# A change to a kernel

A Trainium2 kernel in raw Bass. Each change is traced through the code before it is run; then its result is given, and at the end why.

## The inputs

From the reference program:

~~~python
kernel_name = 'mk_adaln_attn_ffn_d1_seqx_r8_0cfcb1'
~~~

The reference program's inputs, by name, type and shape:

~~~text
x: float32 [8, 128, 128]
cond_1024: float32 [8, 128]
L0_cond_Wx: float32 [128, 128]
L0_cond_Wh: float32 [128, 128]
L0_cond_b: float32 [128]
L0_attn_latent_w: float32 [128, 36]
L0_attn_latent_b: float32 [36]
L0_attn_Wd_w: float32 [16, 128, 36]
L0_attn_Wd_b: float32 [16, 36]
L0_attn_out_w: float32 [576, 128]
L0_attn_out_b: float32 [128]
L0_cond2_conv_b: float32 [128]
L0_cond2_Wp: float32 [128, 128]
L0_cond2_bp: float32 [128]
L0_cond2_Ws: float32 [128, 64]
L0_cond2_bs: float32 [64]
L0_cond2_A_log: float32 [64]
L0_cond2_dt_log: float32 [64]
L0_cond2_Wo: float32 [64, 128]
L0_cond2_bo: float32 [128]
L0_ffn_Wqkv: float32 [6, 128, 3072]
L0_ffn_q_scale: float32 [6, 64]
L0_ffn_k_scale: float32 [6, 64]
L0_ffn_Wo: float32 [6, 1024, 128]
L0_ffn_ln_g: float32 [6, 128]
L0_ffn_ln_b: float32 [6, 128]
L0_ffn_W1: float32 [6, 128, 682]
L0_ffn_b1: float32 [6, 682]
L0_ffn_W2: float32 [6, 341, 128]
L0_ffn_b2: float32 [6, 128]
~~~

## The kernel

This version passes the check below. Parts that the changes do not touch are left out, as marked.

~~~python
from contextlib import ExitStack
import concourse.bass as bass
import numpy as np
from concourse import mybir
ALU = mybir.AluOpType
ACT = mybir.ActivationFunctionType
AX_X = mybir.AxisListType.X
F32 = mybir.dt.float32
BF16 = mybir.dt.bfloat16
F32R = mybir.dt.float32r
I32 = mybir.dt.int32
P = 128
NB = 8
T = 128
D = 128
MASKED = -1e30
AH, AL = 16, 36
ODD = 64
SN = 64
DEPTH, FH, FD, WIN = 6, 16, 64, 32
INNER = FH * FD
# ... lines 22 to 24 left out
UNITS = DEPTH * NB
PV_CUTS = [(0, 6), (6, 11), (11, 16)]
BANK = 512
TANH_CLAMP = 7.99881172180175781
TANH_SMALL = 0.0004
TANH_N = (-2.76076847742355e-16, 2.00018790482477e-13, -8.60467152213735e-11, 5.12229709037114e-08,
# ... lines 31 to 40 stand in the diff
def constants():
    half = np.arange(0, FD, 2, dtype=np.float32)
    inv_freq = (1.0 / 10000.0 ** (half / FD)).astype(np.float32)
    t = np.arange(T, dtype=np.float32)
    freqs = t[:, None] * inv_freq[None, :]
    base = ((half + 0.4 * FD) / (1.4 * FD)).astype(np.float32)
    power = (t - T // 2) / np.float32(WIN // 2)
    scale = (base[None, :] ** power[:, None]).astype(np.float32)
    cos, sin = np.cos(freqs), np.sin(freqs)
    rot = [np.concatenate(a, 1) for a in (
        (cos * scale, cos * scale), (sin * scale, -sin * scale),
        (cos / scale, cos / scale), (sin / scale, -sin / scale))]
# ... lines 53 to 63 left out
def parts_of(c, mask):
    c = np.float32(c)
    upper = (c.view(np.int32) & np.int32(mask)).view(np.float32)
# ... lines 67 to 69 left out
def program(nc, A, out):
    ctx = ExitStack()
    with ctx:
        def sb(name, shape, dt=F32):
            return ctx.enter_context(nc.sbuf_tensor(name, shape, dt))
        def sem(name):
            return ctx.enter_context(nc.semaphore(name))
        bank = ctx.enter_context(nc.psum_tensor("bank", [P, 8, BANK], F32))
        eye = sb("eye", [P, P])
        upto = sb("upto", [P, P])
# ... lines 80 to 86 left out
        wh = sb("wh", [D, D])
# ... lines 88 to 106 left out
        o_w = sb("o_w", [P, 2, INNER // P, D])
# ... lines 108 to 124 left out
        att = sb("att", [P, INNER])
        attT = sb("attT", [P, 8, T])
# ... lines 127 to 145 left out
        sq = sb("sq", [P, 2, BANK])
# ... lines 147 to 167 left out
        w_part = sb("w_part", [P, 2, 2, D], F32R)
        part = sb("part", [P, 2, 2, NB])
        xw = sb("xw", [P, NB])
        sum_h = sb("sum_h", [P, NB])
        sum_x = sb("sum_x", [P, NB])
        pre = sb("pre", [P, NB])
        offset = sb("offset", [P, 2])
# ... lines 175 to 185 stand in the diff
        z_both = sb("z_both", [P, 2 * NB, 2])
        z_part = sb("z_part", [P, 2 * NB, 2])
        q_keep = sb("q_keep", [P, NB, Q_TERMS])
        q_seq = sb("q_seq", [P, NB, Q_TERMS])
        q_trace = sb("q_trace", [P, NB, Q_TERMS])
        h_now = q_trace[:, :, Q_TERMS - 1]
        den_part = sb("den_part", [P, NB, 2])
        q_tmp = sb("q_tmp", [P, 9, NB])
        diag = [tile[:] for tile in diag_tiles]
        tri = [tile[:] for tile in (qT, kT)]
        guess = [tile[:, 0:NB * (D + 1)].rearrange("p (n k) -> p n k", k=D + 1)
                 for tile in (w1[:].rearrange("p a n -> p (a n)"), b1[:].rearrange("p a n -> p (a n)"))]
# ... lines 198 to 204 stand in the diff
        in_gate = sem("in_gate")
        in_const = sem("in_const")
        in_w = sem("in_w")
        stored = sem("stored")
        pool_up = sem("pool_up")
        ones_ready = sem("ones_ready")
# ... lines 211 to 218 left out
        rnn_op = sem("rnn_op")
        h_ready = sem("h_ready")
        split_done = [sem("split_h"), sem("split_x")]
        diag_upper_h = sem("diag_upper_h")
        diag_half_h = sem("diag_half_h")
        diag_lower_h = sem("diag_lower_h")
        diag_x_ready = sem("diag_x_ready")
        tri_h_first = sem("tri_h_first")
        tri_h_second = sem("tri_h_second")
        tri_x = sem("tri_x")
        x_scanned = sem("x_scanned")
        sum_ready = [sem("sum_h"), sem("sum_x")]
        h_static = sem("h_static")
        guessed = [sem("guessed_h"), sem("guessed_x")]
        diff_ready = [sem("diff_h"), sem("diff_x")]
        rest_ready = [sem("rest_h"), sem("rest_x")]
        rest_placed = [sem("rest_placed_h"), sem("rest_placed_x")]
        sum_placed = [sem("sum_placed_h"), sem("sum_placed_x")]
# ... lines 237 to 322 left out
        def value(eng, x):
            return x if isinstance(x, int) else eng.snap(x)
# ... lines 325 to 334 left out
        def _(sp):
            sp.dma_start(x_tok[:], A["x"].rearrange("b t c -> t b c")).then_inc(in_x, 16)
            sp.dma_start(eye[:], A["eye"]).then_inc(in_x, 16)
            sp.dma_start(cond[:], A["cond_1024"]).then_inc(in_x, 16)
            sp.dma_start(upto[:], A["upto"]).then_inc(in_x, 16)
            sp.dma_start(wx[:], A["L0_cond_Wx"]).then_inc(in_rnn, 16)
            sp.dma_start(wh[:], A["L0_cond_Wh"]).then_inc(in_rnn, 16)
# ... lines 342 to 352 left out
            for at in (0, ODD):
                sp.dma_start(latw[:, at:at + AL], A["L0_attn_latent_w"]).then_inc(in_att, 16)
                sp.dma_start(latb[at:at + AL, :], column("L0_attn_latent_b")).then_inc(in_att, 16)
                sp.dma_start(wd[:, :, at:at + AL],
                             A["L0_attn_Wd_w"].rearrange("(j o) c l -> o c j l", o=2)[at // ODD]).then_inc(in_att, 16)
# ... lines 358 to 369 left out
            for src, dst in (("L0_ffn_ln_g", ln_g), ("L0_ffn_ln_b", ln_b)):
                sp.dma_start(dst[:], A[src].rearrange("l c -> c l"), allow_slow_non_contiguous=True).then_inc(in_gate, 16)
            def load_layer(layer, half):
                def row(name):
                    return A[name][bass.ds(layer, 1)]
                for dst, src in (
# ... lines 376 to 381 left out
                    (b2[:, half], row("L0_ffn_b2").to_broadcast([P, D])),
                ):
                    sp.dma_start(dst, src).then_inc(in_w, 16)
            sp.wait_ge(h_ready, T + 1)
            sp.wait_ge(rest_placed[1], 2 * T + 2)
            sp.wait_ge(sum_placed[1], 2 * T + 2)
# ... lines 388 to 390 left out
            for layer in range(2, DEPTH):
                sp.wait_ge(in_w, LAYER_LOADS * layer)
                sp.wait_ge(x_ready, NB * layer)
                load_layer(layer, layer % 2)
            sp.wait_ge(fin_ready, 1)
            sp.dma_start(out.rearrange("b t c -> t b c"), o_fin[:]).then_inc(stored, 16)
# ... lines 397 to 427 stand in the diff
            pool.memset(wd[:], 0.0)
            pool.memset(latw[:], 0.0)
            pool.memset(wdb[:], 0.0)
            pool.memset(latb[:], 0.0)
            pool.memset(kv_aug[:], 1.0).then_inc(pool_up, 1)
            pool.wait_ge(in_const, IN_CONST)
            pool.tensor_copy(masks[:], masks32[:])
            pool.wait_ge(in_x, 64)
            pool.tensor_copy(eye16[:], eye[:])
# ... lines 437 to 451 left out
            def triangle(n, src, half, done):
                rows = slice(4 * half, 4 * half + 4)
                pool.tensor_tensor(tri[n][:, rows, :], upto[:].unsqueeze(1).to_broadcast([P, 4, D]),
                                   src[:, rows].unsqueeze(2).to_broadcast([P, 4, D]), ALU.mult).then_inc(done, 1)
            def difference_x(counts):
                for half in range(2):
                    rows = slice(4 * half, 4 * half + 4)
                    pool.wait_ge(guessed[1], counts[half])
                    pool.tensor_tensor(diff[1][:, rows, :], guess[1][:, rows, 0:D], guess[1][:, rows, 1:],
                                       ALU.subtract).then_inc(diff_ready[1], 1)
            def place_sums(n, counts):
                for half in range(2):
                    rows = slice(4 * half, 4 * half + 4)
                    first, second = (guess[n][:, rows, 1:].rearrange("p n (i c) -> p n i c", c=2)[:, :, :, odd]
                                     for odd in range(2))
                    pool.wait_ge(guessed[n], counts[half])
                    pool.tensor_tensor(adds[n][1][:, rows, :, 0], first,
                                       offset[:, 0:1].unsqueeze(2).to_broadcast([P, 4, PAIRS]), ALU.add)
                    pool.tensor_scalar(adds[n][0][:, rows, :, 1], first, -1.0, OFFSET, ALU.mult, ALU.add)
                    pool.tensor_scalar(adds[n][0][:, rows, :, 2], second, 1.0, -OFFSET, ALU.mult, ALU.add)
                    ins = pool.tensor_scalar(adds[n][1][:, rows, :, 2], second, -1.0, OFFSET, ALU.mult, ALU.add)
                    ins.then_inc(sum_placed[n], 1)
# ... lines 474 to 479 left out
            pool.wait_ge(w_split, 2)
            difference_x((1, 2))
            place_sums(1, (1, 2))
            with pool.Fori(0, T) as t:
                this, two = value(pool, t + 1), value(pool, 2 * t)
# ... lines 485 to 490 stand in the diff
                pool.tensor_copy(hT[:, bass.ds(t, 1), :].rearrange("p a n -> p (a n)"), h_now).then_inc(h_ready, 1)
                place_sums(0, counts[0:2])
                pool.wait_ge(rest_ready[1], counts[1])
                difference_x(counts[2:4])
                pool.wait_ge(x_scanned, this)
                place_sums(1, counts[2:4])
            pool.wait_ge(h_static, T + 1)
            pool.tensor_copy(hT[:, T, :], h_now).then_inc(h_ready, 1)
            pool.wait_ge(in_att, IN_ATT)
            pool.wait_ge(xT_pe, 2)
            pool.tensor_tensor(x_tok[:], x_tok[:], outb[:].unsqueeze(1).to_broadcast([P, NB, D]),
                               ALU.add).then_inc(pool_up, 1)
            def keep(i, par, new, mid, old, ahead):
                if mid:
                    pool.wait_ge(a_x1, value(pool, i))
                    pool.tensor_copy(one(X1, value(pool, i - 1)), x1s[:, 1 - par, :]).then_inc(a_kept, 1)
            slots(pool, NB, 3, keep)
            def slot(i, par, new, score, mid, old, ahead):
                def link(ins, semaphore, count):
                    ins.then_inc(semaphore, 1)
                    pool.wait_ge(semaphore, count)
                i = value(pool, i)
                def chunk(c):
# ... lines 514 to 518 left out
                    pool.tensor_tensor(o, c_, s_[:, :, ::-1, :], ALU.add).then_inc(rot_sum, 1)
# ... lines 520 to 526 left out
                    pool.tensor_tensor(heads_of(qk[:, c, :], 8), heads_of(qk[:, c, :], 8),
                                       rs[:, c, :].unsqueeze(2).to_broadcast([P, 8, FD]),
                                       ALU.mult).then_inc(qk_ready, 1)
                def norm():
                    half = place(pool, i - 2)[2]
                    pool.wait_ge(var_ready, i - 1)
                    link(pool.tensor_tensor(rstd[:, 0:1], mv[:, 1:2], eps[:], ALU.add), ln_link, i - 1)
                    pool.tensor_tensor(rstd[:, 1:2], rstd[:, 0:1], halfs[:, 0:1], ALU.pow).then_inc(rstd_ready, 1)
                    pool.tensor_tensor(xmb[:, par, :], xm[:, par, :], one(b2, half), ALU.add).then_inc(xmb_ready, 1)
                if new:
                    twelve = value(pool, 12 * i)
                    four = value(pool, 4 * i)
                    for c in range(4):
                        chunk(c)
                if mid:
                    norm()
            slots(pool, UNITS, 4, slot)
        @block.scalar
        def _(act):
            act.wait_ge(xT_pe, 2)
# ... lines 547 to 552 stand in the diff
                        ins = act.activation(diag[1][:, d, m, :], eye[:], ACT.Copy, scale=part[:, 1, d, m:m + 1])
                ins.then_inc(diag_x_ready, 1)
            def take_sums(n, counts):
                for half in range(2):
                    act.wait_ge(sum_ready[n], counts[half])
                    act.activation(guess[n][:, 4 * half:4 * half + 4, 1:],
# ... lines 559 to 568 stand in the diff
            act.wait_ge(rnn_const, 2)
            act.wait_ge(split_done[1], 1)
            diagonals_x(0)
            take_sums(1, (1, 2))
            diagonals_x(1)
            place_rests(1, (1, 2))
# ... lines 575 to 590 stand in the diff
                i = value(act, i)
                four = value(act, 4 * i)
                two = value(act, 2 * i)
                def exp(n, sub):
                    act.wait_ge(a_sub, sub)
                    act.activation(prob[:, 1024 * n:1024 * n + 1024], prob[:, 1024 * n:1024 * n + 1024], ACT.Exp,
                                   scale=float(D // AH) ** -0.5).then_inc(a_exp, 1)
# ... lines 598 to 600 left out
                if new:
                    act.wait_ge(a_kv, i + 1)
                    act.activation(kvT[:, par, :], bank[0:ODD + AL, 7, 0:T], ACT.Identity, bias=latb[:],
                                   scale=1.0).then_inc(a_kvT, 1)
# ... lines 605 to 620 left out
                if old:
# ... lines 622 to 625 left out
                    act.activation(one(gate_c, b), bank[SN:2 * SN, 0, 0:T], ACT.Tanh, bias=bpc[SN:2 * SN, :],
                                   scale=1.0).then_inc(g_pre, 1)
                if mid:
                    act.wait_ge(a_zT, two - 1)
                    act.copy(attT[:, 0:3, :], heads_of(bank[:, 4, 0:3 * T], 3, T)).then_inc(a_zTe, 1)
                    act.wait_ge(a_zT, two)
                    act.copy(attT[:, 3, :], bank[:, 5, 0:T])
                    act.copy(attT[0:64, 4, :], bank[0:64, 5, T:2 * T]).then_inc(a_zTe, 1)
# ... lines 634 to 639 left out
            act.activation(gate_e[:], gate_e[:], ACT.Exp, scale=-1.0).then_inc(g_a, 1)
# ... lines 641 to 649 left out
            def slot(i, par, new, score, mid, old, ahead):
# ... lines 651 to 653 left out
                def square(c):
                    act.wait_ge(qkv_ready, value(act, 6 * i) + (c + 1))
                    if c >= 2 or score:
                        act.wait_ge(ss_ready, four + (c - 1))
                    act.activation(sq[:, c % 2, :], bank[:, c % 2, :], ACT.Square).then_inc(sq_ready, 1)
                def values(c):
                    act.wait_ge(qkv_ready, value(act, 6 * i) + (c + 5))
                    if mid:
                        act.wait_ge(pv_ready, 3 * i - 3)
                    act.copy(v_aug[:, par, 8 * c:8 * c + 8, 0:FD], heads_of(bank[:, c, :], 8)).then_inc(v_ready, 1)
                def exp(n, sub):
                    act.wait_ge(s_sub, sub)
                    act.activation(prob[:, 1024 * n:1024 * n + 1024], prob[:, 1024 * n:1024 * n + 1024], ACT.Exp,
                                   scale=8.0).then_inc(s_exp, 1)
# ... lines 668 to 670 left out
                def turned(c):
                    act.wait_ge(qkT_ready, four + (c - 3))
                    dst = (qT, kT)[c % 2]
# ... lines 674 to 712 left out
                if mid:
                    for c in (0, 1):
                        act.wait_ge(attT_ready, two + (c - 3))
                        act.copy(attT[:, 4 * c:4 * c + 4, :], heads_of(bank[:, 4 + c, :], 4, T)).then_inc(attT_copied, 1)
# ... lines 717 to 728 left out
            act.copy(warm[:], eye[:, 0:2]).then_inc(warm_ready, 1)
# ... lines 730 to 732 left out
        def _(dve):
# ... lines 734 to 738 left out
            dve.tensor_copy(h_now, bank[:, 2, 0:NB]).then_inc(h_static, 1)
            count = [0]
            def step(ins):
                count[0] += 1
                ins.then_inc(rnn_op, 1)
                return count[0]
            def after(n):
                dve.wait_ge(rnn_op, n)
            def upper(dst, src):
                return step(dve.tensor_scalar(dst.bitcast(I32), src.bitcast(I32), UPPER, None, ALU.bitwise_and))
            def tt(dst, a, b, op):
                return step(dve.tensor_tensor(dst, a, b, op))
            def split(n, src):
                after(upper(part[:, n, 0, :], src))
# ... lines 753 to 769 stand in the diff
                dve.tensor_tensor(diff[0][:, rows, :],
                                  guess[0][:, rows, 0:D], guess[0][:, rows, 1:],
                                  ALU.subtract).then_inc(diff_ready[0], 1)
# ... lines 773 to 810 stand in the diff
                n_m = step(dve.scalar_tensor_tensor(out=mag, in0=pre[:], scalar=-1.0, in1=pre[:], op0=ALU.mult,
                                                    op1=ALU.max))
                after(n_x)
                twice = xc.unsqueeze(1).to_broadcast([P, 2, NB])
                n_z = tt(z_sq[:].rearrange("p (a n) -> p a n", a=2), twice, twice, ALU.mult)
                after(n_m)
                step(dve.tensor_scalar(big, mag, TANH_SMALL, None, ALU.is_ge))
                n_l = step(dve.tensor_scalar(low, mag, TANH_SMALL, None, ALU.is_lt))
                after(n_z)
                n_u = upper(z_part[:, :, 0], z_sq[:])
                tt(z_both[:], z_sq[:].unsqueeze(2).to_broadcast([P, 2 * NB, 2]),
                   signs[:].unsqueeze(1).to_broadcast([P, 2 * NB, 2]), ALU.mult)
                after(n_u)
# ... lines 824 to 832 stand in the diff
                n_du = upper(den_part[:, :, 0], den)
                after(n_xn)
                n_nq = step(dve.scalar_tensor_tensor(out=nq, in0=q_seq[:, :, 0], scalar=-1.0, in1=rc, op0=ALU.mult,
                                                     op1=ALU.mult))
                n_q0 = tt(q0, q_seq[:, :, 0], rc, ALU.mult)
                after(n_nq)
                n_h = upper(f_part[:, 0:NB, 0], nq)
                tt(den_part[:, :, 1], den, den_part[:, :, 0], ALU.subtract)
                after(n_h)
                n_h = tt(f_part[:, 0:NB, 1], nq, f_part[:, 0:NB, 0], ALU.subtract)
                n_b = tt(q0_big, q0, big, ALU.mult)
                after(n_h)
                products(q_seq[:, :, 1:Q_TERMS - 1].rearrange("p n (a b) -> p n a b", b=2),
                         f_part[:, 0:NB], den_part[:])
# ... lines 847 to 850 left out
                dve.tensor_tensor_scan(
                    q_trace[:].rearrange("p n k -> p (n k)"), q_keep[:].rearrange("p n k -> p (n k)"),
                    q_seq[:].rearrange("p n k -> p (n k)"), 0.0, ALU.mult, ALU.add).then_inc(h_static, 1)
# ... lines 854 to 856 left out
            for n, w in enumerate((wh, wx)):
                w_upper = diff[n][:, 0, :]
                after(upper(w_upper, w[:]))
                dve.tensor_copy(w_part[:, n, 0], w_upper)
                dve.tensor_tensor(w_part[:, n, 1], w[:], w_upper, ALU.subtract).then_inc(w_split, 1)
            dve.wait_ge(xT_sb, 2)
            split(1, xT[:, 0, :])
            open_step(1)
            dve.wait_ge(split_done[1], 1)
            def at_step(m):
                return xT[:, bass.ds(m, 1), :].rearrange("p a n -> p (a n)")
            with dve.Fori(0, T) as t:
# ... lines 869 to 891 stand in the diff
            def maxima(n, ready, done_max, done_sub, count):
                scores = bank[:, 2:4, :].rearrange("p a (h t) -> p (a h) t", t=T)
                dve.wait_ge(ready, count + 1)
                dve.tensor_reduce(mx[:, n, :], scores, AX_X, ALU.max).then_inc(done_max, 1)
                dve.wait_ge(done_max, count + 1)
                dve.tensor_tensor(prob[:, 1024 * n:1024 * n + 1024].rearrange("p (h t) -> p h t", t=T), scores,
                                  mx[:, n, :].unsqueeze(2).to_broadcast([P, 8, T]), ALU.subtract).then_inc(done_sub, 1)
            def latent(i, par, new, mid, old, ahead):
                i = value(dve, i)
                if new:
                    for c in (0, 1):
                        dve.wait_ge(a_q, 2 * i + (c + 1))
                        dve.tensor_tensor(qT[0:ODD + AL, 4 * c:4 * c + 4, :], heads_of(bank[0:ODD + AL, c, :], 4, T),
                                          wdb[:, 4 * c:4 * c + 4].unsqueeze(2).to_broadcast([ODD + AL, 4, T]),
                                          ALU.add).then_inc(a_qT, 1)
                    maxima(0, a_s, a_mx, a_sub, 2 * i)
                if mid:
                    for c in (0, 1):
# ... lines 910 to 914 left out
                        dve.tensor_tensor(att[:, 8 * c * AL:8 * (c + 1) * AL].rearrange("p (h d) -> p h d", d=AL),
                                          y[:, :, 0:AL], rd.unsqueeze(2).to_broadcast([P, 8, AL]),
                                          ALU.mult).then_inc(a_norm, 1)
                if new:
                    maxima(1, a_s, a_mx, a_sub, 2 * i + 1)
                if mid:
# ... lines 921 to 924 left out
                    dve.tensor_tensor(x1s[:, 1 - par, :], bank[:, 6, 0:D], one(x_tok, j), ALU.add).then_inc(a_x1, 1)
# ... lines 926 to 929 left out
            def link(ins):
                last[0] += 1
                ins.then_inc(g_v, 1)
# ... lines 933 to 948 left out
            for c in (0, 1):
                dve.wait_ge(g_out, c + 1)
                dve.tensor_tensor(X[:, 4 * c:4 * c + 4, :], heads_of(bank[:, c, :], 4, D),
                                  bo2[:].unsqueeze(1).to_broadcast([P, 4, D]), ALU.add).then_inc(x_ready, NB // 2)
            def slot(i, par, new, score, mid, old, ahead):
# ... lines 954 to 958 left out
                def rotate(c):
# ... lines 960 to 963 left out
                    for n, dst in ((0, rot_c), (1, rot_s)):
                        table = rope_l[:, bass.ds(layer, 1), 2 * (c % 2) + n, :]
                        ins = dve.tensor_tensor(heads_of(dst[:, c % 2, :], 8), head, table.to_broadcast([P, 8, FD]),
# ... lines 967 to 969 left out
                def normalise(c):
# ... lines 971 to 977 left out
                    dve.tensor_tensor(heads_of(att[:, a * FD:b * FD], b - a), o[:, :, 0:FD],
                                      rd.unsqueeze(2).to_broadcast([P, b - a, FD]), ALU.mult).then_inc(att_ready, 1)
# ... lines 980 to 994 left out
                if old:
                    batch_k, _, half_k = place(dve, i - 3)
                    bias = one(b1, half_k)
                    count = value(dve, 2 * i - 5)
                    dve.wait_ge(hg_ready, count)
                    dve.tensor_tensor(gate_in[:], bank[:, 7, 0:FI], bias[:, FI:2 * FI], ALU.add).then_inc(gate_ready, 1)
                    dve.wait_ge(hg_ready, count + 1)
                    dve.tensor_tensor(val[:], bank[:, 6, 0:FI], bias[:, 0:FI], ALU.add).then_inc(val_ready, 1)
                if old:
                    dve.wait_ge(val_ready, i - 2)
                    dve.wait_ge(gelu_ready, i - 2)
                    dve.tensor_tensor(hg[:], val[:], gate_g[:], ALU.mult).then_inc(mul_ready, 1)
                if mid:
                    mine = xm[:, par, :]
                    dve.wait_ge(o_ready, i - 1)
                    dve.tensor_tensor(mine, bank[:, 6, 0:D], one(X, place(dve, i - 2)[0]), ALU.add).then_inc(xm_ready, 1)
# ... lines 1011 to 1017 left out
                if old:
                    dve.wait_ge(y_ready, i - 2)
                    dve.wait_ge(xmb_ready, i - 2)
                    dve.tensor_tensor(one(X, batch_k), bank[:, 7, 0:D], xmb[:, 1 - par, :], ALU.add).then_inc(x_ready, 1)
                if mid:
                    dve.wait_ge(rstd_ready, i - 1)
                    dve.tensor_scalar(xn[:, 0:64], mine[:, 0:64], mv[:, 0:1], rstd[:, 1:2], ALU.subtract, ALU.mult)
                    dve.tensor_scalar(xn[:, 64:128], bank[:, 6, 0:64], mv[:, 0:1], rstd[:, 1:2], ALU.subtract,
                                      ALU.mult).then_inc(xn_ready, 1)
# ... lines 1027 to 1029 left out
            dve.tensor_tensor(o_fin[:], X[:], X1[:], ALU.add).then_inc(fin_ready, 1)
        @block.tensor
        def _(pe):
            pe.wait_ge(in_x, 64)
            for half in range(2):
                for b in range(4):
                    ins = pe.transpose(bank[:, half, b * T:(b + 1) * T], x_tok[:, 4 * half + b, :], eye[:])
                ins.then_inc(xT_pe, 1)
# ... lines 1038 to 1046 stand in the diff
                          tri[n][:, 4 * half:4 * half + 4, :].rearrange("p n k -> p (n k)"),
                          start=True, stop=True).then_inc(sum_ready[n], 1)
            def sums_x(counts):
# ... lines 1050 to 1086 stand in the diff
                ins.then_inc(done, 1)
            def prob_block(h):
                return 1024 * (h // 8) + 512 * (h % 2) + P * (h % 8 // 2)
            def probs_transposed(c, done):
                for m in range(4):
                    at = prob_block(4 * c + m)
                    ins = pe.transpose(bank[:, 4 + c % 2, m * T:(m + 1) * T], prob[:, at:at + P], eye[:])
                ins.then_inc(done, 1)
            def mask(which):
                for bnk in (2, 3):
                    pe.matmul(bank[:, bnk, :], eye16[:], masks[:, which, :], start=True, stop=True)
            def scores(n, q, k, width, done):
                for m in range(4):
                    for odd in (0, 1):
                        rows = slice(64 * odd, 64 * odd + width)
                        ins = pe.matmul(bank[:, 2 + odd, m * T:(m + 1) * T], q[rows, 4 * n + m, :], k(rows, 4 * n + m),
                                        start=False, stop=True, skip_group_check=True)
                ins.then_inc(done, 1)
            def latent(i, par, new, mid, old, ahead):
# ... lines 1106 to 1122 left out
                if new:
# ... lines 1124 to 1127 left out
                    for c in (0, 1):
# ... lines 1129 to 1132 left out
                        for m in range(4):
                            ins = pe.matmul(bank[0:ODD + AL, c, m * T:(m + 1) * T], wd[:, 4 * c + m, :], hb,
                                            start=True, stop=True)
                        ins.then_inc(a_q, 1)
                    pe.wait_ge(a_kvT, i + 1)
                    pe.transpose(bank[:, 7, T:T + ODD + AL], kvT[:, par, :], eye[0:ODD + AL, 0:ODD + AL]).then_inc(
# ... lines 1139 to 1144 left out
                if old:
# ... lines 1146 to 1148 left out
                    pe.transpose(bank[:, 1, 0:T], x1s[:, par, :], eye[:]).then_inc(a_x1T, 1)
# ... lines 1150 to 1152 left out
                if mid:
# ... lines 1154 to 1157 left out
                    for c in (0, 1):
                        for h in range(8):
                            ins = pe.matmul(bank[:, 6 + c, h * (AL + 1):(h + 1) * (AL + 1)], probT[:, 8 * c + h, :],
# ... lines 1161 to 1178 left out
                if mid:
                    pe.wait_ge(a_zTe, two)
                    for m in range(5):
                        rows = slice(0, P if m < 4 else 64)
                        ins = pe.matmul(bank[:, 6, 0:D], attT[rows, m, :], outw[rows, m, :], start=(m == 0), stop=(m == 4))
# ... lines 1184 to 1192 left out
            for half in range(2):
                for b in range(4):
                    ins = pe.matmul(bank[:, half, b * D:(b + 1) * D], gate_c[:, 4 * half + b, :], wo2[:],
# ... lines 1196 to 1200 left out
            def slot(i, par, new, score, mid, old, ahead):
# ... lines 1202 to 1210 left out
                def project(c):
                    at = (0, INNER, BANK, INNER + BANK, 2 * INNER, 2 * INNER + BANK)[c]
# ... lines 1213 to 1244 left out
                def values(c):
                    a, b = PV_CUTS[c]
                    pe.wait_ge(pT_copied, four + ((b + 3) // 4 - 8))
                    if c == 0:
                        if old:
                            pe.wait_ge(xnT_copied, i - 2)
                        pe.wait_ge(v_ready, two - 2)
                    if c == 1 and not first:
                        pe.wait_ge(x_ready, i + 5)
                    if c == 2:
                        pe.wait_ge(att_ready, 3 * i - 5)
                    for h in range(a, b):
                        ins = pe.matmul(bank[:, 6 + c % 2, (h - a) * (FD + 1):(h - a + 1) * (FD + 1)],
                                        probT[:, h, :], v_aug[:, par, h, :], start=True, stop=True)
                    ins.then_inc(pv_ready, 1)
# ... lines 1260 to 1272 left out
                def attention_out():
# ... lines 1274 to 1277 left out
                    for m in range(8):
                        ins = pe.matmul(bank[:, 6, 0:D], attT[:, m, :], wo_j[:, :, m, :].rearrange("p a n -> p (a n)"),
                                        start=(m == 0), stop=(m == 7))
                    ins.then_inc(o_ready, 1)
                def turn_hidden():
                    pe.wait_ge(mul_ready, i - 2)
                    for m, (a, b) in enumerate(FI_CUTS):
                        ins = pe.transpose(bank[0:b - a, 7, m * T:(m + 1) * T], hg[:, a:b], eye[:])
                    ins.then_inc(hgT_ready, 1)
                def narrow():
                    pe.wait_ge(hgT_copied, i - 2)
                    for m, (a, b) in enumerate(FI_CUTS):
                        ins = pe.matmul(bank[:, 7, 0:D], hgT[0:b - a, m, :],
# ... lines 1291 to 1374 left out
~~~

## The check

Each version is built for the chip and then run in the instruction-level simulator with its race detector on. The run must end, and the outputs must be finite and agree with the reference within bounds. A version can fail by a data race, a semaphore race, a deadlock, NaN or inf, wrong values, a read of memory that it has not written, or a refusal by the build. The simulator fills memory that was never written with NaN and refuses most reads of bytes that still belong to an earlier tile. The race detector takes semaphore waits and drains, with what follows from them, as order. Queue order serves between TensorE's matmuls and transposes, except in the row-tile case below; on another engine it does not order a compute instruction's write after an earlier compute instruction's read, whatever the distance. It also counts as data races, when nothing orders them, two engines on one PSUM bank and 32-partition quadrant, reads included; two matmuls from different row tiles of one tiling mode into one bank and quadrant; and two Pool instructions in which different Q7 cores both read or both write the same 16 partitions, the cores being counted from each operand's start partition. A wait on an engine's compute instruction covers its earlier compute instructions. Most reads of SBUF or PSUM bytes last written under another tensor's name are refused, padding included.

## Change 1, to the kernel above

~~~diff
--- before.py
+++ after.py
@@ -31,10 +31,13 @@
           1.48572235717979e-05, 6.37261928875436e-04, 4.89352455891786e-03)
 TANH_Q = (1.19825839466702e-06, 1.18534705686654e-04, 2.26843463243900e-03, 4.89352518554385e-03)
 TANH_ROUNDS = len(TANH_N) - 1
+DEN_START = TANH_ROUNDS - len(TANH_Q) + 2
 ORDERED_ROUNDS = 4
 UPPER = -4096
 UPPER_16 = -256
-MINUS_S, C_UPPER, PRODUCTS, C_LOWER, PLUS_S, TERMS = 0, 1, 2, 3, 8, 9
+REST_BANKS_H, REST_BANKS_X = (2, 3, 0, 1), (6, 7)
+X_SCAN = ((0, 0), (0, 0), (0, 6), (6, 8))
+TERMS, TERMS_2 = 7, 9
 Q_TERMS = 6
 OFFSET = 12.0
 PAIRS = 64
@@ -175,11 +178,16 @@
         signs = sb("signs", [P, 2])
         coef = sb("coef", [P, TANH_ROUNDS, 2 * NB, 2])
         f_first = sb("f_first", [P, 2 * NB, 3])
-        f_seq = sq[:].rearrange("p a n -> p (a n)")[:, 0:TANH_ROUNDS * 2 * NB * TERMS].rearrange(
-            "p (r n k) -> p r n k", r=TANH_ROUNDS, k=TERMS)
-        f_keep = sb("f_keep", [P, 2 * NB, TERMS])
-        f_trace = sb("f_trace", [P, 2 * NB, TERMS])
-        f_now = f_trace[:, :, PLUS_S]
+        in_sq, at = sq[:].rearrange("p a n -> p (a n)"), 0
+        f_seq, f_keep = [], {}
+        for r in range(1, TANH_ROUNDS + 1):
+            rows, terms = (NB if r < DEN_START else 2 * NB), (TERMS if r <= ORDERED_ROUNDS else TERMS_2)
+            f_seq.append(in_sq[:, at:at + rows * terms].rearrange("p (n k) -> p n k", k=terms))
+            at += rows * terms
+        for terms in (TERMS, TERMS_2):
+            f_keep[terms] = in_sq[:, at:at + 2 * NB * terms].rearrange("p (n k) -> p n k", k=terms)
+            at += 2 * NB * terms
+        f_trace = {terms: sb("f_trace%d" % terms, [P, 2 * NB, terms]) for terms in (TERMS, TERMS_2)}
         f_part = sb("f_part", [P, 2 * NB, 2])
         f_prod = sb("f_prod", [P, 2 * NB, 2])
         z_sq = sb("z_sq", [P, 2 * NB])
@@ -198,7 +206,9 @@
         diff = [qk[:, 2 * n:2 * n + 2, :].rearrange("p a (n k) -> p (a n) k", k=D) for n in range(2)]
         adds = [[qkv_w[:, n, 1536 * m:1536 * m + 1536].rearrange("p (n i c) -> p n i c", n=NB, c=3)
                  for m in range(2)] for n in range(2)]
-        trace = o_w[:].rearrange("p a k c -> p (a k c)")[:, 0:1536].rearrange("p (n i) -> p n i", n=NB)
+        trace_h = o_w[:].rearrange("p a k c -> p (a k c)")[:, 0:1536].rearrange("p (n i) -> p n i", n=NB)
+        trace_x = [tile.rearrange("p (n i) -> p n i", n=NB // 2)
+                   for tile in (att[:, 0:768], attT[:].rearrange("p n k -> p (n k)")[:, 0:768])]
         in_x = sem("in_x")
         in_rnn = sem("in_rnn")
         in_att = sem("in_att")
@@ -397,31 +407,31 @@
             sp.wait_ge(stored, 16)
         @block.gpsimd
         def _(pool):
-            for tile in (coef[:], f_first[:], f_seq, q_keep[:], q_seq[:]):
-                pool.memset(tile, 0.0)
-            pool.memset(f_keep[:], 1.0)
+            for tile in (coef, f_first, sq, q_keep, q_seq, *f_trace.values()):
+                pool.memset(tile[:], 0.0)
             pool.memset(xT[:, T:T + 1, :], 0.0)
             pool.memset(offset[:, 0:1], -OFFSET)
             pool.memset(offset[:, 1:2], OFFSET)
             pool.memset(signs[:, 0:1], -1.0)
             pool.memset(signs[:, 1:2], 1.0).then_inc(rnn_const, 1)
             pool.wait_ge(rnn_const, 1)
-            pool.memset(f_keep[:, :, MINUS_S:MINUS_S + 1], 0.0)
+            for terms, keep_ in f_keep.items():
+                pool.memset(keep_[:, :, 1:terms], 1.0)
             pool.memset(q_keep[:, :, 1:Q_TERMS - 1], 1.0)
             for part_, c in enumerate(parts_of(TANH_N[0], UPPER) + (TANH_N[0],)):
                 pool.memset(f_first[:, 0:NB, part_:part_ + 1], c)
             for side, series in enumerate((TANH_N, TANH_Q)):
                 rows = slice(side * NB, side * NB + NB)
                 for r in range(1, TANH_ROUNDS + 1):
-                    at = r - (len(TANH_N) - len(series))
-                    if at < 0:
+                    if side and r < DEN_START:
                         continue
-                    c = series[at]
+                    c = series[r - (len(TANH_N) - len(series))]
                     c_upper, c_lower = (c, 0.0) if r <= ORDERED_ROUNDS else parts_of(c, UPPER_16)
                     pool.memset(coef[:, r - 1, rows, 0:1], -c)
                     pool.memset(coef[:, r - 1, rows, 1:2], c)
-                    pool.memset(f_seq[:, r - 1, rows, C_UPPER:C_UPPER + 1], c_upper)
-                    pool.memset(f_seq[:, r - 1, rows, C_LOWER:C_LOWER + 1], c_lower)
+                    pool.memset(f_seq[r - 1][:, rows, 1:2], c_upper)
+                    if r > ORDERED_ROUNDS:
+                        pool.memset(f_seq[r - 1][:, rows, 3:4], c_lower)
             for n in range(2):
                 ins = pool.memset(guess[n][:, :, 0:1], OFFSET)
             ins.then_inc(rnn_const, 1)
@@ -485,6 +495,10 @@
                 counts = [value(pool, two + n) for n in (1, 2, 3, 4)]
                 pool.wait_ge(h_static, this)
                 triangle(0, h_now, 1, tri_h_second)
+                pool.wait_ge(split_done[0], this)
+                pool.tensor_tensor(diag[0][:, 1, NB // 2:NB, :], eye[:].unsqueeze(1).to_broadcast([P, NB // 2, D]),
+                                   part[:, 0, 1, NB // 2:NB].unsqueeze(2).to_broadcast([P, NB // 2, D]),
+                                   ALU.mult).then_inc(diag_half_h, 1)
                 pool.wait_ge(guessed[1], counts[1])
                 for half in range(2):
                     triangle(1, at_step(this), half, tri_x)
@@ -547,6 +561,10 @@
             act.copy(xT[:, 0:T, 4:8].rearrange("c t b -> c b t"), heads_of(bank[:, 1, :], 4, T)).then_inc(xT_sb, 1)
             act.wait_ge(bp_pe, 1)
             act.activation(bpc[:], bank[:, 3, 0:1], ACT.Identity, bias=bp[:], scale=1.0).then_inc(bpc_ready, 1)
+            def lower_h(n):
+                for m in (n, n + 1):
+                    ins = act.activation(diag[0][:, 1, m, :], eye[:], ACT.Copy, scale=part[:, 0, 1, m:m + 1])
+                return ins
             def diagonals_x(half):
                 for d in range(2):
                     for m in range(4 * half, 4 * half + 4):
@@ -559,10 +577,12 @@
                                    bank[:, 4 * n + half, :].rearrange("p (n k) -> p n k", k=D), ACT.Identity,
                                    bias=offset[:, 1:2], scale=1.0).then_inc(guessed[n], 1)
             def place_rests(n, counts):
-                for half in range(2):
-                    act.wait_ge(rest_ready[n], counts[half])
-                    src = bank[:, 4 * n + 2 + half, :].rearrange("p (n i c) -> p n i c", n=4, c=2)
-                    rows = slice(4 * half, 4 * half + 4)
+                rows_ = NB // len(counts)
+                for m, c in enumerate(counts):
+                    act.wait_ge(rest_ready[n], c)
+                    rows = slice(rows_ * m, rows_ * m + rows_)
+                    src = bank[:, (REST_BANKS_H, REST_BANKS_X)[n][m], 0:rows_ * D].rearrange(
+                        "p (n i c) -> p n i c", n=rows_, c=2)
                     act.copy(adds[n][0][:, rows, :, 0], src[:, :, :, 0])
                     act.copy(adds[n][1][:, rows, :, 1], src[:, :, :, 1]).then_inc(rest_placed[n], 1)
             act.wait_ge(in_x, 64)
@@ -575,16 +595,16 @@
             with act.Fori(0, T) as t:
                 this, two = value(act, t + 1), value(act, 2 * t)
                 counts = [value(act, two + n) for n in (1, 2, 3, 4)]
+                quarters = [value(act, 4 * t + n) for n in (1, 2, 3, 4)]
                 act.wait_ge(split_done[0], this)
-                for m in range(NB // 2):
-                    ins = act.activation(diag[0][:, 1, m, :], eye[:], ACT.Copy, scale=part[:, 0, 1, m:m + 1])
-                ins.then_inc(diag_lower_h, 1)
+                lower_h(0)
                 take_sums(0, counts[0:2])
-                place_rests(0, counts[0:2])
+                lower_h(2).then_inc(diag_lower_h, 1)
+                place_rests(0, quarters)
+                act.wait_ge(x_scanned, this)
+                take_sums(1, counts[2:4])
                 act.wait_ge(split_done[1], value(act, t + 2))
                 diagonals_x(0)
-                act.wait_ge(x_scanned, this)
-                take_sums(1, counts[2:4])
                 diagonals_x(1)
                 place_rests(1, counts[2:4])
             def latent(i, par, new, mid, old, ahead):
@@ -753,17 +773,16 @@
                 dve.tensor_tensor(part[:, n, 1, :], src, part[:, n, 0, :], ALU.subtract).then_inc(split_done[n], 1)
             def open_step(this):
                 dve.wait_ge(h_static, this)
-                dve.tensor_tensor(tri[0][:, 0:4, :], upto[:].unsqueeze(1).to_broadcast([P, 4, D]),
-                                  h_now[:, 0:4].unsqueeze(2).to_broadcast([P, 4, D]), ALU.mult).then_inc(
+                dve.tensor_tensor(tri[0][:, 0:2, :], upto[:].unsqueeze(1).to_broadcast([P, 2, D]),
+                                  h_now[:, 0:2].unsqueeze(2).to_broadcast([P, 2, D]), ALU.mult).then_inc(
+                    tri_h_first, 1)
+                dve.tensor_tensor(tri[0][:, 2:4, :], upto[:].unsqueeze(1).to_broadcast([P, 2, D]),
+                                  h_now[:, 2:4].unsqueeze(2).to_broadcast([P, 2, D]), ALU.mult).then_inc(
                     tri_h_first, 1)
                 split(0, h_now)
                 dve.tensor_tensor(diag[0][:, 0], eye[:].unsqueeze(1).to_broadcast([P, NB, D]),
                                   part[:, 0, 0, :].unsqueeze(2).to_broadcast([P, NB, D]), ALU.mult).then_inc(
                     diag_upper_h, 1)
-                dve.wait_ge(split_done[0], this)
-                dve.tensor_tensor(diag[0][:, 1, NB // 2:NB, :], eye[:].unsqueeze(1).to_broadcast([P, NB // 2, D]),
-                                  part[:, 0, 1, NB // 2:NB].unsqueeze(2).to_broadcast([P, NB // 2, D]),
-                                  ALU.mult).then_inc(diag_half_h, 1)
             def difference_h(half, halves):
                 rows = slice(4 * half, 4 * half + 4)
                 dve.wait_ge(guessed[0], halves)
@@ -773,38 +792,40 @@
             def scan(n, a, b):
                 for m in range(a, b):
                     step(dve.tensor_tensor_scan(
-                        trace[:, m, :], adds[n][0][:, m].rearrange("p i c -> p (i c)"),
+                        trace_h[:, m, :] if n == 0 else trace_x[m // 4][:, m % 4, :], adds[n][0][:, m].rearrange("p i c -> p (i c)"),
                         adds[n][1][:, m].rearrange("p i c -> p (i c)"), 0.0, ALU.add, ALU.add))
-            def placed(n, halves):
-                dve.wait_ge(rest_placed[n], halves)
-                dve.wait_ge(sum_placed[n], halves)
-            def total(n, dst):
-                after(count[0])
-                return step(dve.scalar_tensor_tensor(out=dst, in0=guess[n][:, :, D], scalar=-OFFSET,
-                                                     in1=trace[:, :, 3 * PAIRS - 1], op0=ALU.add, op1=ALU.add))
+            def placed_x(halves):
+                dve.wait_ge(rest_placed[1], halves)
+                dve.wait_ge(sum_placed[1], halves)
             def products(dst, a, b):
                 return tt(dst, a.unsqueeze(3).to_broadcast([P, a.shape[1], 2, 2]),
                           b.unsqueeze(2).to_broadcast([P, a.shape[1], 2, 2]), ALU.mult)
-            def fused(r):
-                seq = f_seq[:, r - 1]
+            def fused(r, f):
+                seq = f_seq[r - 1]
+                n, terms = seq.shape[1], seq.shape[2]
+                keep_, trace_ = f_keep[terms][:, 0:n], f_trace[terms][:, 0:n]
                 if r > 1:
-                    whole, parts = f_now, f_part[:]
-                    n_hi = upper(f_part[:, :, 0], f_now)
+                    parts = f_part[:, 0:n]
+                    n_hi = upper(parts[:, :, 0], f)
                 else:
-                    whole, parts = f_first[:, :, 2], f_first[:, :, 0:2]
-                n_p = tt(f_prod[:], whole.unsqueeze(2).to_broadcast([P, 2 * NB, 2]), z_both[:], ALU.mult)
+                    f, parts = f_first[:, 0:n, 2], f_first[:, 0:n, 0:2]
+                n_p = tt(f_prod[:, 0:n], f.unsqueeze(2).to_broadcast([P, n, 2]), z_both[:, 0:n], ALU.mult)
                 if r > 1:
                     after(n_hi)
-                    n_lo = tt(f_part[:, :, 1], f_now, f_part[:, :, 0], ALU.subtract)
+                    n_lo = tt(parts[:, :, 1], f, parts[:, :, 0], ALU.subtract)
                 after(n_p)
-                tt(seq[:, :, MINUS_S:PLUS_S + 1:PLUS_S - MINUS_S], f_prod[:], coef[:, r - 1], ALU.add)
+                tt(seq[:, :, 0:terms:terms - 1], f_prod[:, 0:n], coef[:, r - 1, 0:n], ALU.add)
                 if r > 1:
                     after(n_lo)
-                after(products(seq[:, :, PRODUCTS:PRODUCTS + 6].rearrange("p n (a b) -> p n a b", b=3)[:, :, :, 0:3:2],
-                               parts, z_part[:]))
+                if terms == TERMS:
+                    dst = seq[:, :, 2:6].rearrange("p n (a b) -> p n a b", b=2)
+                else:
+                    dst = seq[:, :, 2:8].rearrange("p n (a b) -> p n a b", b=3)[:, :, :, 0:3:2]
+                after(products(dst, parts, z_part[:, 0:n]))
                 after(step(dve.tensor_tensor_scan(
-                    f_trace[:].rearrange("p n k -> p (n k)"), f_keep[:].rearrange("p n k -> p (n k)"),
+                    trace_.rearrange("p n k -> p (n k)"), keep_.rearrange("p n k -> p (n k)"),
                     seq.rearrange("p n k -> p (n k)"), 0.0, ALU.mult, ALU.add)))
+                return f_trace[terms][:, :, terms - 1]
             def tanh():
                 xc, mag, big, small_x, rc, q0, nq, low, q0_big = (q_tmp[:, n, :] for n in range(9))
                 n_x = step(dve.tensor_scalar(xc, pre[:], TANH_CLAMP, -TANH_CLAMP, ALU.min, ALU.max))
@@ -824,9 +845,13 @@
                 n_v = tt(z_part[:, :, 1], z_sq[:], z_part[:, :, 0], ALU.subtract)
                 after(n_l)
                 tt(small_x, low, pre[:], ALU.mult)
+                step(dve.memset(f_trace[TERMS][:, NB:2 * NB, TERMS - 1:TERMS], TANH_Q[0]))
                 after(n_v)
+                f_now = None
                 for r in range(1, TANH_ROUNDS + 1):
-                    fused(r)
+                    if 1 < r < DEN_START:
+                        f_now = f_now[:, 0:NB]
+                    f_now = fused(r, f_now)
                 den = f_now[:, NB:2 * NB]
                 n_rc = step(dve.reciprocal(rc, den))
                 n_xn = tt(q_seq[:, :, 0], xc, f_now[:, 0:NB], ALU.mult)
@@ -869,23 +894,38 @@
                 count[0] = 0
                 this, two = value(dve, t + 1), value(dve, 2 * t)
                 counts = [value(dve, two + n) for n in (1, 2)]
+                quarters = [value(dve, 4 * t + n) for n in (1, 2, 3, 4)]
+                def placed_h(m):
+                    dve.wait_ge(rest_placed[0], quarters[m])
+                    if m % 2 == 0:
+                        dve.wait_ge(sum_placed[0], counts[m // 2])
                 dve.sem_clear(rnn_op)
-                placed(1, counts[1])
+                placed_x(counts[1])
                 split(1, at_step(this))
-                scan(1, 0, 2)
                 for half in range(2):
+                    scan(1, *X_SCAN[half])
                     difference_h(half, counts[half])
-                scan(1, 2, NB)
+                scan(1, *X_SCAN[2])
+                placed_h(0)
+                scan(0, 0, 2)
+                placed_h(1)
+                scan(0, 2, 4)
+                scan(1, *X_SCAN[3])
                 after(count[0])
-                dve.scalar_tensor_tensor(out=sum_x[:], in0=guess[1][:, :, D], scalar=-OFFSET,
-                                         in1=trace[:, :, 3 * PAIRS - 1], op0=ALU.add, op1=ALU.add).then_inc(
-                    x_scanned, 1)
+                for half in range(2):
+                    rows = slice(4 * half, 4 * half + 4)
+                    ins = dve.scalar_tensor_tensor(out=sum_x[:, rows], in0=guess[1][:, rows, D], scalar=-OFFSET,
+                                                   in1=trace_x[half][:, :, 3 * PAIRS - 1], op0=ALU.add, op1=ALU.add)
+                ins.then_inc(x_scanned, 1)
+                placed_h(2)
+                scan(0, 4, 6)
                 dve.wait_ge(x_scanned, this)
                 step(dve.tensor_scalar(xw[:], sum_x[:], rnn_b[:], None, ALU.add))
-                for half in range(2):
-                    placed(0, counts[half])
-                    scan(0, 4 * half, 4 * half + 4)
-                after(total(0, sum_h[:]))
+                placed_h(3)
+                scan(0, 6, 8)
+                after(count[0])
+                after(step(dve.scalar_tensor_tensor(out=sum_h[:], in0=guess[0][:, :, D], scalar=-OFFSET,
+                                                    in1=trace_h[:, :, 3 * PAIRS - 1], op0=ALU.add, op1=ALU.add)))
                 after(tt(pre[:], xw[:], sum_h[:], ALU.add))
                 tanh()
                 open_step(value(dve, t + 2))
@@ -1038,9 +1078,8 @@
             pe.transpose(bank[:, 2, 0:NB], cond[:], eye[0:NB, 0:NB]).then_inc(cond_pe, 1)
             pe.wait_ge(in_const, IN_CONST)
             pe.matmul(bank[:, 3, 0:1], wp[:], conv_b[:], start=True, stop=True).then_inc(bp_pe, 1)
-            def times(bnk, n, w, d, half, start, stop):
-                return pe.matmul(bank[:, bnk, :], w_part[:, n, w],
-                                 diag[n][:, d, 4 * half:4 * half + 4, :].rearrange("p n k -> p (n k)"),
+            def times(dst, n, w, d, a, b, start, stop):
+                return pe.matmul(dst, w_part[:, n, w], diag[n][:, d, a:b, :].rearrange("p n k -> p (n k)"),
                                  start=start, stop=stop)
             def sums(n, half):
                 pe.matmul(bank[:, 4 * n + half, :], (wh, wx)[n][:],
@@ -1050,37 +1089,49 @@
                 for half in range(2):
                     pe.wait_ge(tri_x, counts[half])
                     sums(1, half)
-            def rests(n, counts):
+            def first_product(n, bnk, a, b):
+                times(bank[:, bnk, 0:(b - a) * D], n, 0, 0, a, b, True, False)
+            def rests(n, bnk, a, b):
+                at = bank[:, bnk, 0:(b - a) * D]
+                pe.matmul(at, eye[:], diff[n][:, a:b, :].rearrange("p n k -> p (n k)"), start=False, stop=False)
+                times(at, n, 0, 1, a, b, False, False)
+                times(at, n, 1, 0, a, b, False, False)
+                times(at, n, 1, 1, a, b, False, True).then_inc(rest_ready[n], 1)
+            def rests_x(counts):
                 for half in range(2):
-                    at = 4 * n + 2 + half
-                    pe.wait_ge(diff_ready[n], counts[half])
-                    if n == 1:
-                        pe.wait_ge(diag_x_ready, counts[half])
-                    pe.matmul(bank[:, at, :], eye[:], diff[n][:, 4 * half:4 * half + 4, :].rearrange("p n k -> p (n k)"),
-                              start=True, stop=False)
-                    times(at, n, 0, 0, half, False, False)
-                    times(at, n, 0, 1, half, False, False)
-                    times(at, n, 1, 0, half, False, False)
-                    times(at, n, 1, 1, half, False, True).then_inc(rest_ready[n], 1)
+                    pe.wait_ge(diag_x_ready, counts[half])
+                    first_product(1, REST_BANKS_X[half], 4 * half, 4 * half + 4)
+                    pe.wait_ge(diff_ready[1], counts[half])
+                    rests(1, REST_BANKS_X[half], 4 * half, 4 * half + 4)
             pe.wait_ge(w_split, 2)
             pe.wait_ge(xT_sb, 2)
             pe.wait_ge(h_static, 1)
             pe.wait_ge(bpc_ready, 1)
             sums_x((1, 2))
-            rests(1, (1, 2))
+            rests_x((1, 2))
             with pe.Fori(0, T) as t:
                 this, two = value(pe, t + 1), value(pe, 2 * t)
                 counts = [value(pe, two + n) for n in (1, 2, 3, 4)]
-                pe.wait_ge(tri_h_first, this)
-                sums(0, 0)
+                for m in range(2):
+                    pe.wait_ge(tri_h_first, counts[m])
+                    ins = pe.matmul(bank[:, 0, 2 * m * D:(2 * m + 2) * D], wh[:],
+                                    tri[0][:, 2 * m:2 * m + 2, :].rearrange("p n k -> p (n k)"), start=True, stop=True)
+                ins.then_inc(sum_ready[0], 1)
                 pe.wait_ge(tri_h_second, this)
                 sums(0, 1)
                 pe.wait_ge(diag_upper_h, this)
                 pe.wait_ge(diag_lower_h, this)
                 pe.wait_ge(diag_half_h, this)
-                rests(0, counts[0:2])
+                for half in range(2):
+                    if half:
+                        pe.wait_ge(guessed[0], counts[1])
+                    for m in (2 * half, 2 * half + 1):
+                        first_product(0, REST_BANKS_H[m], 2 * m, 2 * m + 2)
+                    pe.wait_ge(diff_ready[0], counts[half])
+                    for m in (2 * half, 2 * half + 1):
+                        rests(0, REST_BANKS_H[m], 2 * m, 2 * m + 2)
                 sums_x(counts[2:4])
-                rests(1, counts[2:4])
+                rests_x(counts[2:4])
             def transposed(dst, src, cols, n, done):
                 for m in range(n):
                     ins = pe.transpose(dst[:, m * T:(m + 1) * T], src[:, cols + m * P:cols + (m + 1) * P], eye[:])
~~~

### Trace

1. The diff in order.
- Constants: `DEN_START`, rest bank tables, `X_SCAN`, `TERMS` 7 and `TERMS_2` 9.
- Tiles: `f_keep` becomes views of `sq`, as `f_seq` already was; there are two `f_trace` tiles; `trace` splits into `trace_h` (`o_w`) and `trace_x` (`att`, `attT`).
- Pool: new memsets; half of the lower h diagonal moves from DVE to Pool (`diag_half_h`).
- ACT: `lower_h` in pairs; `place_rests` by quarters for h; `take_sums(1)` precedes `diagonals_x(0)`.
- DVE: `tri_h_first` twice per step; `fused` with variable rows and terms; a memset of `f_trace`; h and x scans interleaved.
- PE: the h sums of bank 0 in two pieces; h rests in banks 2, 3, 0, 1; first products start the groups.

2. Does the packing fit `sq`, 1024 floats per partition? `TANH_N` has 7 entries, so there are 6 rounds and DEN_START = 6-4+2 = 4. Rounds 1 to 3 take 8*7 = 56 each (168), round 4 takes 112, rounds 5 and 6 take 144 each (288): 568. The keeps add 112 and 144, giving 824. The new f_trace tiles total 256 floats, against the 288 of the removed f_keep and f_trace tiles, so space shrinks.

3. Are all the bytes initialised? `sq` and both traces are zeroed, `pool.wait_ge(rnn_const, 1)` follows, then `keep_[:, :, 1:terms]` becomes 1.0, leaving index 0 at zero, which resets the scan per row. Side 1 skips r < 4, so no f_seq row index exceeds its 8-row views. DVE reads these tables only after `guessed`, from ACT, which passed `act.wait_ge(rnn_const, 2)`.

4. The polynomial. At 7 terms, 0:7:6 addresses 0 and 6, products go to 2..5, and the constant is at 1. At 9 terms, 0:9:8 gives 0 and 8, products land at 2, 4, 5, 7, and the low constant at 3. The dropped entries held zeros, so the sums stand. The denominator at r=4 uses series index 4-3 = 1 and needs f = TANH_Q[0] in rows 8..15. The memset puts that in column 6 of `f_trace[TERMS]`. Rounds 1 to 3 scan only rows 0..7, so it survives; round 4 takes all 16 rows since `1 < r < DEN_START` is false.

5. Is that memset ordered? It goes through `step`, and `after(n_p)` in round 1 waits on a later DVE instruction, so it is complete long before round 4. The previous trip's reads of column 6 were in round 5: `n_hi`, `n_p` and `n_lo`, each waited on. Each scan's overwrite of the trace likewise follows waits on all three readers of f. `f_prod`'s reader is covered by `after(products(...))`. No gap here.

6. PSUM for h. Trip t=0: sums go to bank 0 (two 256-column matmuls after `tri_h_first` 1 and 2) and bank 1. Both pieces use `start=True`; the PSUM page says a start clears bits and not data, and each piece is a complete group, so the second does no harm. Quarters 0 and 1 go to banks 2 and 3. Earlier readers of those were the cond copy and `bpc`, closed by `h_static` 1 and `bpc_ready`. Quarters 2 and 3 reuse banks 0 and 1, which ACT reads in `take_sums(0)`: `pe.wait_ge(guessed[0], counts[1])` closes that. On the next trip bank 0 is written after `tri_h_first` 3, behind `h_static` 2, behind `placed_h(3)` waiting `rest_placed[0]` 4. The same holds at t=127 with 509 to 512.

7. The accumulation. `first_product` starts banks 2 and 3, then each group continues with `start=False` in its own bank, so no start clears an open group. Does the order change the values? Before it was diff, then the upper product; now it is the upper product, then diff. The first two addends merely swap, and that addition commutes; the remaining three products keep their order.

8. x rests: the first product enters bank 6 before `diff_ready[1]`. Could ACT still be reading the previous rests? PE waits `diag_x_ready` 2t+3, produced by `diagonals_x(0)`, which ACT issues after the previous `place_rests(1)`. A wait on an engine's compute instruction covers its earlier compute instructions, so it is closed. Bank 7 uses 2t+4 likewise.

9. The moved Pool diagonal. `pool.wait_ge(split_done[0], this)` guards `part`; the value is 1 before t=0 and t+1 at trip t. PE waits `diag_half_h` this, also one per trip. The next rewrite of `part[:,0,1]` lies behind h rests, hence behind that wait. Diagonal slots 4..7 were last read by PE a trip earlier, before `h_static`. Pool reads and writes SBUF on all 128 partitions from partition 0, so the operands are legal.
With the DVE wait removed, does anything in `open_step` lose order? The upper diagonal reads `part[:,0,0]`, waited by `after(upper(...))`, which also covers both triangle writes and leaves no pending `rnn_op` increment before `sem_clear`.

10. Is there a cycle at t=0? ACT: `lower_h(0)`, sums 1 and 2, `lower_h(2)`, four rests, then `x_scanned` 1. Sums need only triangles. Rests need diagonals and `diff_ready[0]` 1 and 2, which DVE issues before any `placed_h`. DVE reaches `x_scanned` after quarters 1 and 2 and `sum_placed[0]` 1; Pool issues `place_sums(0)` before its own waits for `guessed[1]` 3 and `x_scanned`. ACT then takes x sums; PE's `sums_x` needs `tri_x` 3 and 4, which Pool made earlier. The diagonals then need `split_done[1]` 2, done at the head of DVE's trip. Every wait has an earlier supplier.

11. Scan buffers. `trace_x[m // 4][:, m % 4, :]` is 4 by 192 = 768, inside 1024. `scan(1)` covers 0..6 and 6..8, `scan(0)` four pairs. `after(count[0])` precedes `sum_x` and `sum_h`; next-trip writes follow `x_scanned` and the wait on `sum_h`. Does the early `take_sums(1)` overwrite `guess[1]` under a reader? `x_scanned` covers DVE, and `placed_x` before it covers Pool's `place_sums(1)` and the earlier difference. ACT's x rests overwrite `adds[1]` after the same wait. Later writes of `att` and `attT` come under their own names: DVE rewrites `att` and ACT fills `attT` from products derived from the finished recurrence.

12. Loads into `o_w` and `qkv_w` wait `h_ready` T+1 and `rest_placed[1]` 2T+2; that semaphore still gains two per trip plus two. Only `rest_placed[0]` and `rest_ready[0]` went to four, and their printed waiters use `quarters`. Left-out lines that name removed constants cannot be seen.

13. Weighing: nothing found fails. The riskiest new access is the reuse of banks 0 and 1 for h quarters 2 and 3, closed by `pe.wait_ge(guessed[0], counts[1])`, with the next trip closed through `placed_h(3)` and `h_static`. The second risk is the seeded denominator, closed by the row limits in rounds 1 to 3. The forecast is a pass.

Verdict before the run: it passes the check (chance of passing: 84 in 100).

### Result

The version passed the check.

## Why change 1 passed

A near version failed with a data race:

~~~text
RaceCondition: Single-core race (core 0)
WRITE(o_w) without proper synchronization with prior op WRITE(o_w) which is DVE instruction #22, but this WRITE is only synchronized with DVE instructions through #20.
Prior Instruction I-1844 : DVE TensorScalarPtr out=[dt.float32@o_w_set:[[2048, 128], [1, 192]]] in=[dt.float32@qkv_w_set+3072:[[6144, 128], [1, 192]], 0, dt.float32@qkv_w_set+4608:[[6144, 128], [1, 192]]] op0=AluOpType.add reverse0=False op1=AluOpType.add reverse1=False apply_transpose=False is_tensor_scalar_addr=False is_scalar_tensor_tensor=True is_tensor_tensor_scan=True negate_second_output=False  update:S[rnn_op]++1
[cut]
~~~

From that version to this one (the hunks that bear on the fault; one other is left out):

~~~diff
--- before.py
+++ after.py
@@ -207,5 +207,7 @@
         adds = [[qkv_w[:, n, 1536 * m:1536 * m + 1536].rearrange("p (n i c) -> p n i c", n=NB, c=3)
                  for m in range(2)] for n in range(2)]
-        trace = o_w[:].rearrange("p a k c -> p (a k c)")[:, 0:1536].rearrange("p (n i) -> p n i", n=NB)
+        trace_h = o_w[:].rearrange("p a k c -> p (a k c)")[:, 0:1536].rearrange("p (n i) -> p n i", n=NB)
+        trace_x = [tile.rearrange("p (n i) -> p n i", n=NB // 2)
+                   for tile in (att[:, 0:768], attT[:].rearrange("p n k -> p (n k)")[:, 0:768])]
         in_x = sem("in_x")
         in_rnn = sem("in_rnn")
@@ -791,13 +793,9 @@
                 for m in range(a, b):
                     step(dve.tensor_tensor_scan(
-                        trace[:, m, :], adds[n][0][:, m].rearrange("p i c -> p (i c)"),
+                        trace_h[:, m, :] if n == 0 else trace_x[m // 4][:, m % 4, :], adds[n][0][:, m].rearrange("p i c -> p (i c)"),
                         adds[n][1][:, m].rearrange("p i c -> p (i c)"), 0.0, ALU.add, ALU.add))
             def placed_x(halves):
                 dve.wait_ge(rest_placed[1], halves)
                 dve.wait_ge(sum_placed[1], halves)
-            def total(n, dst):
-                after(count[0])
-                return step(dve.scalar_tensor_tensor(out=dst, in0=guess[n][:, :, D], scalar=-OFFSET,
-                                                     in1=trace[:, :, 3 * PAIRS - 1], op0=ALU.add, op1=ALU.add))
             def products(dst, a, b):
                 return tt(dst, a.unsqueeze(3).to_broadcast([P, a.shape[1], 2, 2]),
@@ -915,7 +913,9 @@
                 scan(1, *X_SCAN[3])
                 after(count[0])
-                dve.scalar_tensor_tensor(out=sum_x[:], in0=guess[1][:, :, D], scalar=-OFFSET,
-                                         in1=trace[:, :, 3 * PAIRS - 1], op0=ALU.add, op1=ALU.add).then_inc(
-                    x_scanned, 1)
+                for half in range(2):
+                    rows = slice(4 * half, 4 * half + 4)
+                    ins = dve.scalar_tensor_tensor(out=sum_x[:, rows], in0=guess[1][:, rows, D], scalar=-OFFSET,
+                                                   in1=trace_x[half][:, :, 3 * PAIRS - 1], op0=ALU.add, op1=ALU.add)
+                ins.then_inc(x_scanned, 1)
                 placed_h(2)
                 scan(0, 4, 6)
~~~

The tightest place is the interleaving of the scans on DVE: `scan(1, *X_SCAN[2])` (rows 0 to 5), then `scan(0, 0, 2)` and `scan(0, 2, 4)`, then `scan(1, *X_SCAN[3])` (rows 6 and 7), and only then `after(count[0])` and the `sum_x` reads. No `rnn_op` wait stands between the x scans and the first h scans. `placed_h` waits for ACT and Pool, whose counted work depends on this trip's DVE work only up to `difference_h`, issued before the x scans, so it proves nothing about the x scans' completion.

The near version wrote both chains to one `trace` in `o_w`. Its message names the prior write: `o_w_set` at the row start, 192 elements, inputs at `qkv_w_set+3072` and `+4608`. These are `adds[1][0]` and `adds[1][1]` at row 0, so it is the x scan with m = 0. The later write is cut; it is likely the h scan of row 0. That write was synchronized only through #20, while the prior one is #22. The rule comes from the check and the message: queue order on DVE does not order these writes.

In that layout an h scan would also replace the x row's last element before `sum_x` reads it (not run as a value error).

Here `trace_h[:, m, :] if n == 0 else trace_x[m // 4][:, m % 4, :]` gives each chain its own bytes: `o_w` for h, `att` and `attT` for x. The `sum_x` reads take `trace_x[half]` after `after(count[0])`.

On a chip. No chip run of this version is shown, and a pass in the simulator leaves that open.

The trace in hindsight. The forecast was right. Step 11 comes nearest: it checks the new buffers' size and the waits before their reads. It does not say that h scans now run among unfinished x scans, the reason for separate buffers; step 13 ranks PSUM reuse and the seed higher.

Step 5 is false in "The previous trip's reads of column 6 were in round 5": rounds 2, 3 and 4 read it too, and round 4 reads all 16 rows, the seeded 8 to 15 included. Those reads are also waited on, so the conclusion stands.

The recounts 824, 768 and 509 to 512 hold. Step 12's layer loads rest partly on left-out lines. The pass settles its doubt that left-out code still names a removed constant on the path built.

To carry over. When two scan chains on one DVE queue are interleaved, check whether they share a scratch tile: the check's race detector needs a wait or an explicit drain between their writes, or separate bytes, and waits on other engines' placements need not cover the earlier scans.
